# A change to a kernel

A Trainium2 kernel in raw Bass. Each change is traced through the code before it is run; then its result is given, and at the end why.

## The inputs

From the reference program:

~~~python
kernel_name = 'mk_lm_tower_d4_tok_ids256_r4_a9d2ee'
~~~

The reference program's inputs, by name, type and shape:

~~~text
x: int32 [16, 256]
L0_tok_emb: float32 [50257, 64]
L0_tok_W: float32 [64, 64, 9]
L0_tok_b: float32 [64]
L0_attn_Wq: float32 [64, 64]
L0_attn_Wkv: float32 [128, 64]
L0_attn_Wproj: float32 [64, 64]
L0_attn_bproj: float32 [64]
L0_ffn_route_id: int32 [64]
L0_ffn_Wi: float32 [128, 64]
L0_ffn_bi: float32 [128]
L0_ffn_Wr: float32 [2, 16, 128, 128]
L0_ffn_br: float32 [2, 16, 128]
L0_ffn_Ws: float32 [2, 1, 128, 128]
L0_ffn_bs: float32 [2, 1, 128]
L0_ffn_Wo: float32 [64, 128]
L0_ffn_bo: float32 [64]
L1_attn_Wq: float32 [64, 64]
L1_attn_bq: float32 [64]
L1_attn_Wk: float32 [64, 64]
L1_attn_bk: float32 [64]
L1_attn_Wv: float32 [64, 64]
L1_attn_bv: float32 [64]
L1_attn_Wl: float32 [64, 64]
L1_attn_bl: float32 [64]
L1_attn_gamma: float32 [64]
L1_attn_beta: float32 [64]
L1_ffn_gamma: float32 [64]
L1_ffn_beta: float32 [64]
L1_ffn_Wr: float32 [64, 8]
L1_ffn_br: float32 [8]
L1_ffn_W1: float32 [8, 64, 128]
L1_ffn_b1: float32 [8, 128]
L1_ffn_W2: float32 [8, 128, 64]
L1_ffn_b2: float32 [8, 64]
L2_attn_W_Q: float32 [256, 64]
L2_attn_W_K: float32 [64, 64]
L2_attn_W_V: float32 [64, 64]
L2_attn_wq: float32 [4, 64]
L2_attn_wk: float32 [64]
L2_attn_wv: float32 [64]
L2_attn_Wg0: float32 [64, 128]
L2_attn_bg0: float32 [64]
L2_attn_Wg1: float32 [64, 128]
L2_attn_bg1: float32 [64]
L2_attn_Wout: float32 [64, 128]
L2_attn_bout: float32 [64]
L2_ffn_router_w: float32 [8, 64]
L2_ffn_w1: float32 [8, 64, 64]
L2_ffn_b1: float32 [8, 64]
L2_ffn_w2: float32 [8, 64, 64]
L2_ffn_b2: float32 [8, 64]
L3_attn_h0: float32 [64, 64, 1]
L3_attn_numerators: float32 [2, 64, 64, 8]
L3_attn_denumerator: float32 [64, 64, 8]
L3_ffn_attention_mask: float32 [8, 1, 1, 1024]
L3_ffn_wr: float32 [64, 1]
L3_ffn_br: float32 [1]
L3_ffn_w1: float32 [64, 256]
L3_ffn_b1: float32 [256]
L3_ffn_w2: float32 [256, 64]
L3_ffn_b2: float32 [64]
~~~

## The kernel

This version passes the check below. Parts that the changes do not touch are left out, as marked.

~~~python
from contextlib import ExitStack
import concourse.bass as bass
from concourse import mybir
F32 = mybir.dt.float32
BF16 = mybir.dt.bfloat16
I32 = mybir.dt.int32
ALU = mybir.AluOpType
ACT = mybir.ActivationFunctionType
AX = mybir.AxisListType.X
P = 128
B, T, D = 16, 256, 64
CHUNKS = B // 2
# ... lines 13 to 42 left out
def staircase(engine, stages, depth, then=None):
# ... lines 44 to 55 left out
def rouse(nc, C, bank, count):
    for _ in range(count):
        nc.tensor.transpose(bank[:, 0:P], C["ident"], C["ident"])
# ... lines 59 to 75 left out
        self.S = semaphores(nc, prefix, NORM_SEMAPHORES)
# ... lines 77 to 128 left out
def token_convolution(nc, H, PS, C, dram):
    with ExitStack() as ctx:
        S = semaphores(nc, "tok",
                        "const ids windows_read winT_low winT_high winT_ps0 winT_ps1 winT2_low winT2_high "
                        "tailT yT_ps yT y_ps h_new")
# ... lines 134 to 171 left out
        def _(pe):
# ... lines 173 to 214 left out
            rouse(nc, C, PS[3][:, 1, :], 20)
# ... lines 216 to 269 left out
        S = semaphores(nc, "lin",
                        "ones qk_ps neg expneg qk ctx_ps cm attn_ps den inv a aT_ps aT proj_ps proj h_new xT_ps xT v_ps "
                        "v1")
# ... lines 273 to 497 left out
        S = semaphores(nc, "rff",
                        "h_new z0_ps z1_ps z0 z1 o_ps xT_ps xT hid_ps h0 h1 h2 oT_ps oT")
# ... lines 500 to 620 left out
def batchnorm_attention(nc, H, PS, C, dram):
    with ExitStack() as ctx:
        S = semaphores(nc, "bna",
                        "h_plus_x bn_var bn_rstd v_ps v score_ps top bound probT_ps probT_low inv out_ps "
                        "scaled attn FT no_sum lower_sum halves aggregated sum1_ps sum1_moved sum2 sum2_ps spread_ps "
                        "bn_mean bn_gap bn_spread bn_gain centred y_ps h_new xT_ps xT qk_ps qk prob probT_high aT_ps aT attnT_ps y")
# ... lines 627 to 645 left out
        both = sb("both", [P, 2])
        mean, var, gain = sb("bn_mean", [P, 1]), sb("bn_var", [P, 1]), sb("bn_gain", [P, 1])
# ... lines 648 to 655 left out
        def _(sp):
            C.load(sp, "coef")
            C.denominators.load(sp)
# ... lines 659 to 675 left out
        def _(vec):
# ... lines 677 to 743 left out
            nc.vector.tensor_scalar(mean[:], PS[0][:, 0, 1:2], 1.0 / TOKENS, None, ALU.mult).then_inc(S["bn_mean"], 1)
            vec.wait_ge(S["bn_mean"], 1)
            nc.vector.tensor_tensor(shift[:], shift[:], mean[:], ALU.subtract).then_inc(S["bn_mean"], 1)
            vec.wait_ge(S["bn_mean"], 2)
# ... lines 748 to 770 left out
        def _(act):
# ... lines 772 to 796 left out
            stages = [(6, copy_FT), (4, copy_aT), (3, copy_probT), (2, exponentials), (1, add_bqk), (0, copy_xT)]
            staircase(act, stages, 7)
            for s in range(SQUARED_FIRST):
                C.denominators.move(act, s, [PS[2 + s % 2][:]])
            act.wait_ge(S["bn_gain"], 1)
            for c in range(CHUNKS):
                at = slice(c * T, (c + 1) * T)
                act.wait_ge(S["centred"], c + 1)
                nc.scalar.activation(junk[:, at], FT[:, at], ACT.Relu, bias=C["bna_beta"], scale=gain[:]).then_inc(S["y"], 1)
            for s in range(SQUARED_FIRST, SQUARED_TAIL):
                C.denominators.move(act, s, [PS[2 + s % 2][:]])
        @block.tensor
        def _(pe):
            ident = C["ident"]
            pe.wait_ge(C.sem("base"), C.count("base"))
            pe.wait_ge(C.sem("early"), C.count("early"))
            def turn_x(it, w):
                pe.wait_ge(S["normed"], it * W + w + 1)
                if later(it):
                    pe.wait_ge(S["FT"], it * W + (w + 1 - W))
                for u in range(U):
                    ins = nc.tensor.transpose(PS[w][:, 0, u * P:(u + 1) * P],
                                              xn[:, w, 2 * u:2 * u + 2, :].rearrange("p g f -> p (g f)"), ident)
                ins.then_inc(S["xT_ps"], 1)
            def queries_keys_values(it, w):
                pe.wait_ge(S["xT"], it * W + w + 1)
                nc.tensor.matmul(PS[w][:, 0, 0:T], C["bna_wq"], xT[:, w], start=True, stop=True)
                nc.tensor.matmul(PS[w][:, 0, T:2 * T], C["bna_wk"], xT[:, w], start=True, stop=True)\
                    .then_inc(S["qk_ps"], 1)
                for u in range(U):
                    ins = nc.tensor.matmul(PS[w][:, 1, u * P:(u + 1) * P], xT[:, w, u * P:(u + 1) * P], C["bna_wv"],
                                           start=True, stop=True)
                ins.then_inc(S["v_ps"], 1)
            def scores(it, w):
                pe.wait_ge(S["qk"], it * W + w + 1)
                pe.wait_ge(S["v"], it * W + w + 1)
                for u in range(U):
                    for half in range(2):
                        ins = nc.tensor.matmul(PS[w][:, half, u * T:(u + 1) * T], q[lane(half), w, u * P:(u + 1) * P],
                                               kT[lane(half), w], start=True, stop=True)
                ins.then_inc(S["score_ps"], 1)
            def turn_prob(it, w):
                pe.wait_ge(S["prob"], it * W + w + 1)
                for half in range(2):
                    for kt in range(U):
                        for u in range(U):
                            at = (kt * U + u) * P
                            ins = nc.tensor.transpose(PS[w][:, half, at:at + P],
                                                      prob[:, w, half * U + u, kt * P:(kt + 1) * P], ident)
                ins.then_inc(S["probT_ps"], 1)
            def weigh_values(it, w):
                pe.wait_ge(S["probT_low"], it * W + w + 1)
                pe.wait_ge(S["probT_high"], it * W + w + 1)
                for kt in range(U):
                    for half in range(2):
                        ins = nc.tensor.matmul(PS[w][lane(half), 0, 0:T], v[:, w, kt, lane(half)],
                                               probT[:, w, half, kt * T:(kt + 1) * T],
                                               start=(kt == 0), stop=(kt == 1))
                ins.then_inc(S["aT_ps"], 1)
            def output(it, w):
                pe.wait_ge(S["aT"], it * W + w + 1)
                for u in range(U):
                    ins = nc.tensor.matmul(PS[w][:, 1, u * P:(u + 1) * P], aT[:, w, u * P:(u + 1) * P], C["bna_wl"],
                                           start=True, stop=True)
                ins.then_inc(S["out_ps"], 1)
            def turn_output(it, w):
                pe.wait_ge(S["attn"], it * W + w + 1)
                for u in range(U):
                    ins = nc.tensor.transpose(PS[w][:, 0, u * P:(u + 1) * P],
                                              attn[:, w, 2 * u:2 * u + 2, :].rearrange("p g f -> p (g f)"), ident)
                ins.then_inc(S["attnT_ps"], 1)
            stages = [(6, turn_output), (5, output), (4, weigh_values), (3, turn_prob), (2, scores),
                      (1, queries_keys_values), (0, turn_x)]
            staircase(pe, stages, 7)
            halves = C["bna_halves"].rearrange("p (k n) -> p k n", k=3)
            def denominators(s):
                C.denominators.transform(pe, C, s, [PS[2 + s % 2][:, c, :] for c in range(2)])
            pe.wait_ge(S["FT"], CHUNKS)
            denominators(0)
            pe.wait_ge(S["lower_sum"], CHUNKS + 1)
# ... lines 877 to 883 stand in the diff
            pe.wait_ge(S["aggregated"], 1)
# ... lines 885 to 893 stand in the diff
                for u in range(U):
# ... lines 895 to 903 stand in the diff
PAIR = 2 * T
NP = CHUNKS // 2
class GateBuffers:
    def __init__(self, sb):
        small, wide = [P, W * G4], [P, W * G4, E8]
        self.m, self.m2, self.e, self.r, self.er = (sb("gate_" + x, small) for x in ("m", "m2", "e", "r", "er"))
        self.logit, self.d, self.eq, self.first, self.rest, self.second, self.w = (
            sb("gate_" + x, wide) for x in ("logit", "d", "eq", "first", "rest", "second", "w"))
GATE_STEPS = 18
class Gating:
    def __init__(self, nc, v, S, prio, t):
        self.nc, self.v, self.S, self.t = nc, v, S, t
        self.prio = bcast(prio, 1, W * G4)
    def done(self, it, n, ins):
        ins.then_inc(self.S["gate"], 1)
        self.v.wait_ge(self.S["gate"], it * GATE_STEPS + n)
    def first(self, it, ps, br):
        nc, t, e8 = self.nc, self.t, lambda ap: bcast(ap, 2, E8)
        self.done(it, 1, nc.vector.tensor_tensor(t.logit[:], ps, br, ALU.add))
        self.done(it, 2, nc.vector.tensor_reduce(t.m[:], t.logit[:], AX, ALU.max))
        self.done(it, 3, nc.vector.tensor_tensor(t.d[:], t.logit[:], e8(t.m[:]), ALU.subtract))
        self.done(it, 4, nc.vector.scalar_tensor_tensor(t.eq[:], t.d[:], 0.0, self.prio, ALU.is_ge, ALU.mult))
        self.done(it, 5, nc.vector.tensor_reduce(t.m[:], t.eq[:], AX, ALU.max))
        self.done(it, 6, nc.vector.tensor_tensor(t.first[:], t.eq[:], e8(t.m[:]), ALU.is_equal))
        self.done(it, 7, nc.vector.scalar_tensor_tensor(t.rest[:], t.first[:], -1e30, t.d[:], ALU.mult, ALU.add))
        self.done(it, 8, nc.vector.tensor_reduce(t.m2[:], t.rest[:], AX, ALU.max))
    def second(self, it):
        nc, t, e8 = self.nc, self.t, lambda ap: bcast(ap, 2, E8)
        self.done(it, 9, nc.vector.tensor_tensor(t.eq[:], t.rest[:], e8(t.m2[:]), ALU.is_equal))
        self.done(it, 10, nc.vector.tensor_tensor(t.eq[:], t.eq[:], self.prio, ALU.mult))
        self.done(it, 11, nc.vector.tensor_reduce(t.m[:], t.eq[:], AX, ALU.max))
        self.done(it, 12, nc.vector.tensor_tensor(t.second[:], t.eq[:], e8(t.m[:]), ALU.is_equal))
    def weights(self, it):
        nc, t, e8 = self.nc, self.t, lambda ap: bcast(ap, 2, E8)
        self.v.wait_ge(self.S["exp"], it + 1)
        self.done(it, 13, nc.vector.tensor_scalar(t.r[:], t.e[:], 1.0, None, ALU.add))
        self.done(it, 14, nc.vector.reciprocal(t.r[:], t.r[:]))
        self.done(it, 15, nc.vector.tensor_tensor(t.er[:], t.e[:], t.r[:], ALU.mult))
        nc.vector.tensor_tensor(t.first[:], t.first[:], e8(t.r[:]), ALU.mult).then_inc(self.S["gate"], 1)
        self.done(it, 17, nc.vector.tensor_tensor(t.second[:], t.second[:], e8(t.er[:]), ALU.mult))
        self.done(it, 18, nc.vector.tensor_tensor(t.w[:], t.first[:], t.second[:], ALU.add))
class Plan:
    def __init__(self, stats, apply, turn, copy, logits, gate, parts, expand):
        self.stats, self.apply, self.turn, self.copy, self.logits, self.gate, self.parts, self.expand = (
            stats, apply, turn, copy, logits, gate, parts, expand)
AHEAD = {
    128: Plan(stats=0, apply=2, turn=(5, 7), copy=(6, 8), logits=9, gate=(10, 11, 12), parts=13, expand=(14, 15)),
    64: Plan(stats=0, apply=1, turn=(2, 3), copy=(3, 4), logits=4, gate=(5, 5, 6), parts=6, expand=(7, 7)),
}
def gelu_moe(nc, H, PS, C, dram, pre, hid, again):
    per = P // hid
    SL = E8 // per
    plan = AHEAD[hid]
    with ExitStack() as ctx:
        S = semaphores(nc, pre,
                       "y_ps h_plus_x h_new gw_read yT b2_split b2 logit_ps exp gate parts parts_zero identb "
                       "gT_ps gT gelu gate_ps gw sel xT_ps xT hid_ps")
        sb = lambda name, shape, dt=F32: ctx.enter_context(nc.sbuf_tensor(f"{pre}_{name}", shape, dt))
        N, xc, xn = C.norm, C.norm.xc, C.norm.xn
        S.update(N.S)
        xT = sb("xT", [P, CHUNKS * T])
        t = GateBuffers(sb)
        parts = sb("parts", [P, W * 2, D // (U * E8), U * E8], BF16)
        rest = [sb(f"parts_rest{k}", [P, W * 2, U * E8]) for k in range(2)]
        gT = sb("gT", [P, CHUNKS * T], BF16)
        sel = sb("sel", [P, SL * P], BF16)
        identb = sb("identb", [P, P], BF16)
        b2b, b2r = sb("b2b", [P, PARTS, D], BF16), [sb(f"b2r{k}", [P, D]) for k in range(2)]
        g = sb("g", [P, 2, 2, PAIR])
        gw = sb("gw", [P, 2, 2, PAIR])
        yT = sb("yT", [P, 2, PAIR])
        block = ctx.enter_context(nc.Block())
        hx = lambda it: (lambda w: groups(chunk_of(H, it, w)))
        pair_of = lambda ap, pair: ap[:, pair * PAIR:(pair + 1) * PAIR]
        banks = [PS[k // 2][:, k % 2, :] for k in range(2 * W)]
        hid_bank, gate_bank, y_bank, ahead_bank = banks[0:3], banks[3:5], banks[5:7], banks[7]
        spare_banks = [gate_bank, y_bank]
        opening_bank = hid_bank[2]
        ahead_logits = ahead_bank[:, 0:W * G4 * E8]
        lane = lambda half, n=D: slice(half * D, half * D + n)
# ... lines 984 to 1009 left out
        def _(v):
# ... lines 1011 to 1076 left out
            if again:
                for s in range(SQUARED_TAIL):
                    C.denominators.add_squares(v, s)
            else:
                for n in range(4 * STEPS - 4, 4 * STEPS - 2):
                    C.denominators.invert(v, n)
# ... lines 1083 to 1086 left out
            if again:
                for s in range(SQUARED_TAIL, STEPS):
                    C.denominators.add_squares(v, s)
            for k in range(2):
                expand(0, k)
            for i, (pair, s) in enumerate(steps):
# ... lines 1093 to 1102 left out
                if again and i in M1_PIECES:
                    C.denominators.invert(v, M1_PIECES.index(i))
                if not again and i in M2_PIECES:
                    C.denominators.invert(v, 4 * STEPS - 2 + M2_PIECES.index(i))
                if not again and i in M2_SCALES:
                    C.denominators.scale(v, M2_SCALES.index(i))
# ... lines 1109 to 1117 left out
            if not again:
                C.denominators.scale(v, STEPS - 1)
# ... lines 1120 to 1122 left out
        def _(act):
# ... lines 1124 to 1140 left out
            if again:
                for s in range(SQUARED_TAIL, STEPS):
                    C.denominators.move(act, s, spare_banks[s % 2])
# ... lines 1144 to 1159 left out
        def _(pe):
# ... lines 1161 to 1230 left out
            if again:
                for s in range(SQUARED_TAIL, STEPS):
                    C.denominators.transform(pe, C, s, spare_banks[s % 2])
            hidden(0)
            rouse(nc, C, opening_bank, 10 if again else 24)
# ... lines 1236 to 1238 left out
            if again:
                pe.wait_ge(C.denominators.moved, STEPS)
            rouse(nc, C, gate_bank[1], 8)
# ... lines 1242 to 1264 left out
            rouse(nc, C, hid_bank[0], 10)
# ... lines 1266 to 1280 left out
def window_attention(nc, H, PS, C, dram):
    with ExitStack() as ctx:
        S = semaphores(nc, "win",
                        "zeros kv_ms kv_rms ms rms roped v pv_ps0 pv_ps1 tables masks mixed_ps mixed squares kv_sums square_sums kv_rmsed rmsed "
                        "rope_terms qT_ps qT score_ps top shifted prob probT_ps probT inv O0 O1 "
                        "back_terms0 back_terms1 turned0 turned1 OT_ps OT y_ps biased h_new xT_ps xT kv_ps kv q_ps kT_ps kT")
# ... lines 1287 to 1378 left out
        def _(vec):
# ... lines 1380 to 1469 left out
            def then(n):
# ... lines 1471 to 1478 left out
                if n in WIN_PIECES:
                    C.denominators.invert(vec, len(M1_PIECES) + WIN_PIECES.index(n))
# ... lines 1481 to 1530 left out
        def _(pe):
# ... lines 1532 to 1640 left out
            def then(n):
                if n == 0:
# ... lines 1643 to 1648 left out
                    rouse(nc, C, PS[3][:, 1, :], 16)
                if n == 520:
                    pe.wait_ge(S["h_new"], W + 1)
                if n % 4 == 0:
                    if 58 <= n < 228:
                        rouse(nc, C, PS[3][:, 1, :], 5 if n < 115 else 3 if n < 172 else 1)
                    if 520 <= n < 660:
                        rouse(nc, C, PS[0][:, 1, :], 2 if n < 620 else 4)
# ... lines 1657 to 1659 left out
            rouse(nc, C, PS[0][:, 1, :], 8)
# ... lines 1661 to 1669 left out
SQUARED_FIRST = 3
# ... lines 1671 to 1727 left out
def rational_convolution(nc, H, PS, C, dram):
    with ExitStack() as ctx:
        S = semaphores(nc, "rat",
                        "zeros coef_ps terms ht ht_last xf_ps xf nyq nyq_done hf_ps bias hf_re hf_im ends prod_ps prod_even "
                        "prod_odd prodT_ps x1 Y out_ps h_new")
# ... lines 1733 to 1735 left out
        ht = C.denominators.ht
# ... lines 1737 to 1760 left out
        def _(pool):
# ... lines 1762 to 1764 left out
            def ratio(s):
                pool.wait_ge(S["terms"], s + 1)
                of, to = terms[:, s % 2], C.denominators.of(s)
# ... lines 1768 to 1779 left out
        def _(v):
# ... lines 1781 to 1801 left out
            def products(s):
                k = s % 2
                v.wait_ge(S["coef_ps"], 2 * s + 2)
                v.wait_ge(C.denominators.ready, s + 1)
                if s >= 2:
                    v.wait_ge(S["ht"], 2 * s - 2)
                for a in range(2):
                    ins = nc.vector.tensor_tensor(terms[:, k, a], PS[k][:], bcast(C.denominators.of(s)[:, a], 1, 2),
# ... lines 1810 to 1817 left out
            last, to = terms[:, (STEPS - 1) % 2], C.denominators.of(STEPS - 1)
# ... lines 1819 to 1916 left out
        def _(pe):
# ... lines 1918 to 2011 left out
            rouse(nc, C, banks[0], 16)
# ... lines 2013 to 2018 left out
        S = semaphores(nc, "dep",
                        "stored h_plus_x wb wn_ps wn compared taken scale y_ps ys h_new xT_ps xT wb_ps hid_ps "
                        "hid yT_ps yT")
# ... lines 2022 to 2402 left out
def tower(nc, dram, layout, out):
    with ExitStack() as ctx:
        H = ctx.enter_context(nc.sbuf_tensor("H", [P, CHUNKS * CW], F32))
        PS = [ctx.enter_context(nc.psum_tensor(f"PS{w}", [P, 2, 512], F32)) for w in range(W)]
        C = Packed(nc, ctx, layout, dram)
        minus_half = ctx.enter_context(nc.sbuf_tensor("minus_half", [P, W * G4], F32))
        C.minus_half = minus_half
        euler = ctx.enter_context(nc.sbuf_tensor("euler", [P, W * G4], F32))
        C.euler = euler
        C.out = out
# ... lines 2413 to 2427 left out
        for stage in stages:
            if stage is batchnorm_attention:
                denominators_ctx = ctx.enter_context(ExitStack())
                inverse_ctx = ctx.enter_context(ExitStack())
                C.denominators = Denominators(nc, denominators_ctx, inverse_ctx, dram)
                squares_ctx = ctx.enter_context(ExitStack())
                C.denominators.hold_squares(squares_ctx)
# ... lines 2435 to 2466 left out
~~~

## The check

Each version is built for the chip and then run in the instruction-level simulator with its race detector on. The run must end, and the outputs must be finite and agree with the reference within bounds. A version can fail by a data race, a semaphore race, a deadlock, NaN or inf, wrong values, a read of memory that it has not written, or a refusal by the build. The simulator fills memory that was never written with NaN and refuses most reads of bytes that still belong to an earlier tile.

## Change 1, to the kernel above

~~~diff
--- before.py
+++ after.py
@@ -877,7 +877,6 @@
             nc.tensor.matmul(PS[0][:, 0, 0:1], halves[lower, 0, :], running[:, CHUNKS:], start=True, stop=True)\
                 .then_inc(S["sum1_ps"], 1)
             denominators(1)
-            denominators(2)
             pe.wait_ge(S["sum2"], 1)
             nc.tensor.matmul(PS[0][:, 0, 1:2], halves[upper, 1, :], total1[upper, :], start=True, stop=True)\
                 .then_inc(S["sum2_ps"], 1)
@@ -885,9 +884,11 @@
             nc.tensor.matmul(PS[0][:, 0, 2:4], halves[:, 0, :], both[:], start=True, stop=True)
             nc.tensor.matmul(PS[0][:, 0, 4:5], halves[:, 2, :], both[:, 0:1], start=True, stop=True)\
                 .then_inc(S["spread_ps"], 1)
+            spare = PS[0][:, 0, P:]
+            denominators(2)
+            denominators(SQUARED_FIRST)
+            rouse(nc, C, spare, 8)
             for c in range(CHUNKS):
-                if c == CHUNKS - 1:
-                    denominators(SQUARED_FIRST)
                 pe.wait_ge(S["y"], c + 1)
                 if c >= 3:
                     pe.wait_ge(S["h_new"], c - 2)
@@ -895,9 +896,11 @@
                     at = c * T + u * P
                     ins = nc.tensor.transpose(y_banks[c % 3][:, u * P:(u + 1) * P], junk[:, at:at + P], ident)
                 ins.then_inc(S["y_ps"], 1)
+                if 1 <= c < CHUNKS - 1:
+                    rouse(nc, C, spare, 1)
             for s in range(4, SQUARED_TAIL):
                 denominators(s)
-            rouse(nc, C, PS[0][:, 0, :], 4)
+                rouse(nc, C, spare, 8)
 E8 = 8
 PARTS = 3
 PW = PARTS * U * E8
~~~

### Trace

1. The diff, in order.
   - Hunk 1 removes `denominators(2)` from before `pe.wait_ge(S["sum2"], 1)`.
   - Hunk 2 adds `spare = PS[0][:, 0, P:]`, then `denominators(2)`, `denominators(SQUARED_FIRST)` (s = 3) and `rouse(nc, C, spare, 8)` after the matmul that increments `spread_ps`. It removes s = 3 from trip c = 7.
   - Hunk 3 adds one rouse on `spare` for c = 1..6.
   - Hunk 4 turns the final `rouse(PS[0][:, 0, :], 4)` into `rouse(spare, 8)` inside the loop over s from 4.

2. Shapes. `rouse` writes `bank[:, 0:P]`. `spare` is 384 columns wide and starts at column 128, so each rouse writes fp32 columns 128..255 of PS[0] bank half 0, on 128 partitions. That is in bounds, and the operands are the same identity as before. No buffer is added, so space does not change.

3. Can moving s = 2 deadlock? ScalarE runs its staircase, then `C.denominators.move` for s = 0, 1, 2, then waits for `bn_gain`. PE must reach `transform` 2 for move 2 to finish. PE now first waits for `sum2` and `aggregated`. The printed ScalarE lines give no producer of either between move 0 and the `bn_gain` wait, and `mean` and `shift` are made on VectorE. VectorE therefore proceeds to `aggregated` without move 2. No cycle shows.

4. Is there a bank cycle at s = 3? It uses PS[3], last used by s = 1. Move 1 stands before ScalarE's `bn_gain` wait, so it can complete. s = 2 uses PS[2] after move 0. Move 3 comes after the eight `y` activations. Transforms are still issued as 0, 1, 2, 3, 4..., so counts that follow s keep their order. The body of `transform` is left out; the bank reuse follows the same pairs s and s-2. This closes on the moves placed before `bn_gain`.

5. Do the rouses hit live transposes? `y_banks` is left out. The old final rouse wrote PS[0] half 0 columns 0..127 right after the y transposes with no `h_new` wait printed, which fits `y_banks` lying elsewhere. At c = 1, 3 and 6 the added rouse writes only PS[0] half 0. By then `wait_ge(S["y"], c + 1)` has passed, and y follows `act.wait_ge(S["bn_gain"], 1)`, so the statistics in that bank have been consumed. The in-loop and tail rouses close on that chain.

6. The eight rouses before the loop are different. Just before them PE writes columns 2:4 and 4:5 of `PS[0][:, 0]` and increments `spread_ps`. VectorE consumes these sums on its way to `var` and `gain`; its exact reading lines are left out, but these matmuls have no other purpose, and the mean path shows the form: `tensor_scalar(mean[:], PS[0][:, 0, 1:2], ...)`. Is VectorE's read of columns 2..4 complete before the first rouse write? PE has passed only `aggregated` >= 1, which precedes these matmuls. After them come transforms 2 and 3 on PS[2] and PS[3], dependent at most on moves 0 and 1, all before `bn_gain`. Nothing printed makes PE wait for a VectorE result after `spread_ps`. The first such wait is `pe.wait_ge(S["y"], 1)`, issued after the rouses.

7. Do disjoint columns save it? Columns 128..255 and 2..4 share no bytes, so values survive. Both lie in one 2 KiB bank, on all four quadrants. The Trainium skill's PSUM page says a TensorE write and a VectorE read of one bank and quadrant at once collide even at disjoint columns, and it asks for semaphore guards by bank. The guard is missing here: the write can meet the read.

8. Do the transposes disturb accumulation? All sums in the bank were complete with start and stop set, and no group stays open there. Cleared bits do no harm, so no wrong value arises from this.

9. Before the change, PE touched PS[0] half 0 again only after eight `y` waits, which follow `bn_gain`; that ordering covered the spread reads. The new early rouse loses it, while transforms 2 and 3 merely put some time between.

10. Weighing. Deadlock, bounds and data values close. The open fault is the pre-loop rouse against VectorE's reads of the spread sums and of the mean's column 1 in the same bank, unordered on every schedule, though actual overlap depends on timing and the detector must judge by bank. The forecast is a PSUM bank conflict, with doubt because the bytes are disjoint and the reader's lines are left out.

Verdict before the run: it fails with a data race (chance of passing: 42 in 100).

### Result

The version failed with a data race.

~~~text
PsumBankConflict: PSUM bank conflict (core 0): DVE READ(PS0) and the earlier PE WRITE(PS0) both use PSUM bank 0, partitions 0-31, and nothing orders them: the earlier instruction is PE instruction #936 and engine DVE is only synchronized with PE instructions through #924.
Prior Instruction I-3798 :  PE Matmult out=[dt.float32@PS0_set+128:[[1024, 128], [1, 128]]] in=[dt.float32@w_base_set:[[576, 128], [1, 128]], dt.float32@w_base_set:[[576, 128], [1, 128]]] start_tensor_calc=True stop_tensor_calc=True is_transpose=True tile_size=(128, 128) tile_position=(0, 0) 
Current Instruction I-3220 : DVE TensorScalarPtr wait:S[bna_spread_ps]>=1 out=[dt.float32@bna_bn_gap_set:[[1, 128], [1, 1]]] in=[dt.float32@PS0_set+4:[[1024, 128], [1, 1]], 0.5] op0=AluOpType.mult reverse0=False op1=AluOpType.bypass reverse1=False apply_transpose=False is_tensor_scalar_addr=False is_scalar_tensor_tensor=False is_tensor_tensor_scan=False negate_second_output=False  update:S[bna_bn_gap]++1
~~~

## Trying a fix

Step 6 found it: PE #936, a pre-loop rouse into `PS0_set+128`, meets VectorE's `bn_gap` read at `PS0_set+4`, ordered only through PE #924. The rouses need a bank without pending readers; `y_banks[0]` keeps them early, whereas a wait on `y` would delay them.

~~~diff
--- before.py
+++ after.py
@@ -888,5 +888,5 @@
             denominators(2)
             denominators(SQUARED_FIRST)
-            rouse(nc, C, spare, 8)
+            rouse(nc, C, y_banks[0], 8)
             for c in range(CHUNKS):
                 pe.wait_ge(S["y"], c + 1)
~~~

`y_banks[0]` likely lies outside PS[0] half 0, PS[2] and PS[3]. Its earlier readers should be covered by the wait for `FT` at `CHUNKS`, and its next writer is PE at c = 0, in queue order. No semaphore count or buffer changes. The remaining rouses on `spare` follow `y`, hence `bn_gain`. The left-out definition of `y_banks` and a possible later VectorE read of the sums leave some doubt. Chance of passing: 85 in 100.

The patched version passed the check.

The run confirms that the kernel with this patch passes; it was not run on a chip. Putting the eight rouses on `y_banks[0]` cures the fault: they leave the bank that VectorE still reads, and no wait is added. They stay early, so nothing of the change is given up but their target. The try guessed at the left-out `y_banks`; the pass supports that it was free. No other printed line needs mending.

## Why change 1 failed

The deciding rule is in the message and the Trainium skill's PSUM page: accesses by two engines to one bank and quadrant need an order, even at disjoint columns. Before the change the waits on `y` supplied it.

By the PSUM page an actual overlap on a chip raises `PSUM_COLLISION` and can spoil the read. Whether these two would overlap in time was not run.

The trace in hindsight. The forecast was right. Steps 6 and 7 decided it. The message settles the doubts of step 10: the checker judges by bank and quadrant, and the reader is the `bn_gap` instruction on column 4.

Step 1 is false in "Hunk 4 turns the final": the diff has three hunks, and the tail change stands in the third with the in-loop rouse. Step 5 is inexact in "right after the y transposes": in the old code the loop of `denominators(s)` from s = 4 stands between those transposes and the final rouse.

Step 5 and the bank claim of step 9 rest on `y_banks`, which is left out. Steps 3 and 4 rest on left-out VectorE lines and on the body of `transform`; the patched version keeps that order of transforms and passed, so the simulator meets no deadlock there. Step 6 inferred the reader from left-out lines.

To carry over. When warming transposes are moved earlier into spare columns of a PSUM bank, check that each VectorE or ScalarE access to that bank and quadrant, read or write, is ordered before or after them, since disjoint columns give no protection.
